# A change to a kernel

A Trainium2 kernel in Tile for eight cores. Each change is traced through the code before it is run; then its result is given, and at the end why.

## The inputs

From the reference program:

~~~python
kernel_name = 'mk_flamingo_gated_d2_seqx_r8_aba2fa'
~~~

The reference program's inputs, by name, type and shape, before any split over the cores:

~~~text
x: bfloat16 [4, 256, 256]
ctx_1024: bfloat16 [4, 256, 128]
g_xattn: bfloat16 [2]
g_ffn: bfloat16 [2]
L0_xattn_Wq: bfloat16 [128, 128]
L0_xattn_bq: bfloat16 [128]
L0_xattn_Wk: bfloat16 [128, 128]
L0_xattn_bk: bfloat16 [128]
L0_ffn_gate_w: bfloat16 [1408, 256]
L0_ffn_down_w: bfloat16 [256, 704]
L0_ffn_gate_norm_w: bfloat16 [256]
L0_ffn_down_norm_w: bfloat16 [704]
L1_xattn_Wq: bfloat16 [256, 2048]
L1_xattn_Wk: bfloat16 [128, 2048]
L1_xattn_Wv: bfloat16 [128, 2048]
L1_xattn_Wo: bfloat16 [2048, 256]
L1_xattn_gq: bfloat16 [128]
L1_xattn_gk: bfloat16 [128]
L1_ffn_gate_w: bfloat16 [64, 256]
L1_ffn_gu_w: bfloat16 [64, 128, 256]
L1_ffn_dp_w: bfloat16 [64, 256, 64]
L1_ffn_sh_gate_w: bfloat16 [64, 256]
L1_ffn_sh_up_w: bfloat16 [64, 256]
L1_ffn_sh_down_w: bfloat16 [256, 64]
L1_ffn_sh_gate1_w: bfloat16 [1, 256]
~~~

## The kernel

This version passes the check below.

~~~python
import math
from concourse import mybir
import concourse.bass as bass
F32 = mybir.dt.float32
F16 = mybir.dt.float16
BF = mybir.dt.bfloat16
I32 = mybir.dt.int32
ACT = mybir.ActivationFunctionType
ALU = mybir.AluOpType
AX = mybir.AxisListType
OFF = 192.0
HOFF = 1536.0
EPS = 1e-5
LNEXP, SILU = "natural_log_exp_and_others", "silu_and_others"
def input_shard_spec():
    every = ("core_a", "core_b", "hbm")
    return {
        "x": (("core_a", "core_b"), "hbm", None),
        "ctx_1024": (("core_a", "core_b"), None, None),
        "L1_ffn_gu_w": (every, None, None),
        "L1_ffn_dp_w": (every, None, None),
    }
def kernel(tc, ins, outs):
    E = mybir.EngineType
    with tc.sbuf_pool(name="sb", bufs=1) as sb, tc.sbuf_pool(name="wk", bufs=1, reuse_waits="tile") as wk, \
            tc.psum_pool(name="psum", bufs=1) as pp, tc.tile_pool(name="dram", bufs=1, space=bass.MemoryType.DRAM) as dp:
        with tc.manual_schedule(engines={E.PE, E.Activation, E.DVE, E.Pool, E.SP}):
            body(tc, ins, outs, sb, wk, pp, dp)
def body(tc, ins, outs, sb, wk, pp, dp):
    nc = tc.nc
    V, S, G, T = nc.vector, nc.scalar, nc.gpsimd, nc.tensor
    def ps(name, dtype=F32, tag="c"):
        return pp.tile([128, 512 if dtype == F32 else 1024], dtype, name=name, tag=tag, bufs=1 if tag == "acc" else 3)
    def work(name, shape, tag, bufs, dtype=BF):
        return wk.tile(shape, dtype, name=name, tag=tag, bufs=bufs)
    def tile(name, shape, dtype=BF):
        return sb.tile(shape, dtype, name=name)
    def load(q, name, shape, src, dtype=BF):
        t = sb.tile(shape, dtype, name=name)
        q.dma_start(out=t[:], in_=src)
        return t
    def small(name, n=1, dtype=F32):
        return sb.tile([128, n], dtype, name=name)
    def const(name, val):
        t = sb.tile([128, 1], F32, name=name)
        V.memset(t[:], val)
        return t
    aux = pp.tile([128, 512], F32, name="aux", tag="aux", bufs=1)
    ident = tile("ident", [128, 128])
    V.memset(ident[:], 1.0)
    dummy = tile("dummy", [128, 128])
    V.memset(dummy[:], 0.0)
    G.affine_select(out=ident[:], in_=ident[:], compare_op=ALU.is_equal, fill=0.0, base=0,
                    pattern=[[-1, 128]], channel_multiplier=1)
    def warm(n, tag=None):
        o = ps("wm", F32, tag)[:, 384:512] if tag else aux[:, 384:512]
        for _ in range(n):
            T.matmul(o, dummy[:], dummy[:], start=True, stop=True)
    ctxn = load(nc.sync, "ctxn", [128, 2, 128], ins["ctx_1024"][:].rearrange("o (k p) c -> p (o k) c", p=128))
    wq0 = load(S, "wq0", [128, 128], ins["L0_xattn_Wq"][:])
    wk0 = load(nc.sync, "wk0", [128, 128], ins["L0_xattn_Wk"][:])
    gun = load(nc.sync, "gun", [128, 8, 256], ins["L1_ffn_gu_w"][:].rearrange("e p h -> p e h"))
    xt = load(S, "xt", [128, 256], ins["x"][:].rearrange("o t d -> (o t) d"))
    gw = load(nc.sync, "gw", [128, 11, 256], ins["L0_ffn_gate_w"][:].rearrange("(a p) h -> p a h", p=128))
    ga = tile("ga", [128, 2])
    gb = tile("gb", [128, 2])
    with nc.allow_non_contiguous_dma(reason="small vectors"):
        bq0 = load(G, "bq0", [128, 1], ins["L0_xattn_bq"][:].rearrange("(p o) -> p o", o=1))
        G.dma_start(out=ga[:], in_=ins["g_xattn"][:].partition_broadcast(128))
    dw = load(nc.sync, "dw", [128, 2, 704], ins["L0_ffn_down_w"][:].rearrange("(a p) i -> p a i", p=128))
    wk1 = load(nc.sync, "wk1", [128, 2048], ins["L1_xattn_Wk"][:])
    dpn = tile("dpn", [128, 2, 8, 64])
    for j in range(2):
        nc.sync.dma_start(out=dpn[:, j], in_=ins["L1_ffn_dp_w"][:].rearrange("e (p j) i -> p j e i", j=2)[:, j])
    with nc.allow_non_contiguous_dma(reason="small vectors"):
        G.dma_start(out=gb[:], in_=ins["g_ffn"][:].partition_broadcast(128))
        gn1 = load(G, "gn1", [128, 256], ins["L0_ffn_gate_norm_w"][:].partition_broadcast(128))
        gn2 = load(G, "gn2", [128, 704], ins["L0_ffn_down_norm_w"][:].partition_broadcast(128))
        gq = load(G, "gq", [128, 1], ins["L1_xattn_gq"][:].rearrange("(p o) -> p o", o=1))
        gk = load(G, "gk", [128, 1], ins["L1_xattn_gk"][:].rearrange("(p o) -> p o", o=1))
    wq1 = load(nc.sync, "wq1", [128, 2, 2048], ins["L1_xattn_Wq"][:].rearrange("(k p) f -> p k f", p=128))
    wv1 = load(nc.sync, "wv1", [128, 2048], ins["L1_xattn_Wv"][:])
    wo1 = load(nc.sync, "wo1", [128, 16, 256], ins["L1_xattn_Wo"][:].rearrange("(k p) f -> p k f", p=128))
    rtn = tile("rtn", [128, 256])
    nc.sync.dma_start(out=rtn[0:64, :], in_=ins["L1_ffn_gate_w"][:])
    nc.sync.dma_start(out=rtn[64:65, :], in_=ins["L1_ffn_sh_gate1_w"][:])
    shn = tile("shn", [128, 256])
    nc.sync.dma_start(out=shn[0:64, :], in_=ins["L1_ffn_sh_gate_w"][:])
    nc.sync.dma_start(out=shn[64:128, :], in_=ins["L1_ffn_sh_up_w"][:])
    sdn = load(nc.sync, "sdn", [128, 2, 64], ins["L1_ffn_sh_down_w"][:].rearrange("(p j) i -> p j i", j=2))
    ones = tile("ones", [128, 1])
    V.memset(ones[:], 1.0)
    moff = tile("moff", [128, 1])
    V.memset(moff[:], -OFF)
    twos = tile("twos", [128, 1])
    V.memset(twos[:], 2.0)
    mone = tile("mone", [128, 1])
    V.memset(mone[:], -1.0)
    onesf = tile("onesf", [128, 128], F32)
    V.memset(onesf[:], 1.0)
    c_zero = const("c_zero", 0.0)
    c_eps = const("c_eps", EPS)
    FK = (1.0 + EPS) ** -0.5
    c_eps2 = const("c_eps2", EPS * EPS / (1.0 + EPS))
    c_epsd = const("c_epsd", 128.0 * EPS)
    c_f1q = const("c_f1q", math.log(FK * 127e5))
    c_f2q = const("c_f2q", 0.5 * math.log(704.0) + math.log(127e5))
    c_off = const("c_off", -OFF)
    c_poff = const("c_poff", OFF)
    identf = tile("identf", [128, 128], F32)
    V.tensor_copy(identf[:], ident[:])
    identh = tile("identh", [128, 128], F16)
    V.tensor_copy(identh[:], ident[:])
    selk = tile("selk", [32, 16])
    V.tensor_tensor(selk[:], ident[0:32, 0:16], ident[0:32, 16:32], ALU.add)
    def transpose(out, in_, k=128):
        T.transpose(out, in_, {F32: identf, F16: identh, BF: ident}[in_.dtype][0:k, 0:k])
    act_set, act = S.preload_act_table_set, S.activation
    def rsqrt(name, src, bias, scale=1.0, n=1, outs=()):
        l = small(name + "_l", n)
        act(l[:], src, ACT.Ln, bias=bias[:], scale=scale)
        res = []
        for i, c in enumerate(outs or (c_zero,)):
            r = small(name + str(i), n)
            act(r[:], l[:], ACT.Exp, bias=c[:], scale=-0.5)
            res.append(r)
        return res if outs else res[0]
    def stats(name, src):
        st = small(name + "_st", 6)
        V.bn_stats(st[:], src)
        mv = small(name + "_mv", 2)
        V.bn_aggr(mv[:], st[:])
        return mv
    act_set(LNEXP)
    gwf = gw[:].rearrange("p a h -> p (a h)")
    dwf = dw[:].rearrange("p a i -> p (a i)")
    asum = small("asum", 4)
    gr = [work("gr", [128, 1408], "f28", 3) for _ in range(2)]
    grd = work("grd", [128, 1408], "f28", 3)
    def sum_w(col, w, start):
        for i in range(w.shape[1] // 128):
            T.matmul(aux[:, col:col + 1], w[:, i * 128:(i + 1) * 128], mone[:], start=(start and i == 0), stop=False)
    def sum_r(col, r, stop):
        for i in range(r.shape[1] // 128):
            T.matmul(aux[:, col:col + 1], r[:, i * 128:(i + 1) * 128], twos[:], start=False, stop=(stop and i == 10))
    def mean_mm(col, j):
        T.matmul(aux[:, col:col + 1], onesf[:], asum[:, j:j + 1], start=True, stop=True)
    def mean_of(name, col, numel):
        mean = small(name + "_m")
        V.tensor_scalar(mean[:], aux[:, col:col + 1], 1.0 / numel, 1e-5, ALU.mult, ALU.max)
        return mean
    def tanh_of(name, g):
        t = small(name, 2)
        act(t[:], g[:], ACT.Exp, bias=c_zero[:], scale=2.0)
        def add():
            V.tensor_scalar(t[:], t[:], 1.0, None, ALU.add)
        def inv():
            V.reciprocal(t[:], t[:])
        def last():
            V.tensor_scalar(t[:], t[:], -2.0, 1.0, ALU.mult, ALU.add)
        return t, (add, inv, last)
    kr = work("kr", [128, 16, 256], "kr8", 1)
    sqk = {}
    pks = {}
    def kpm(hp, tag="p"):
        pks[hp] = ps("pk", F32, tag)
        for i in range(2):
            hh = hp * 2 + i
            T.matmul(pks[hp][:, i * 256:(i + 1) * 256], wk1[:, hh * 128:(hh + 1) * 128], ctxT[:], start=True, stop=True)
    def kps(hp):
        S.copy(kr[:, hp * 2:hp * 2 + 2, :].rearrange("p a k -> p (a k)"), pks[hp][:])
        sqk[hp] = work("sqk", [128, 512], "k8", 8)
    def ksq(hp, sq=G):
        kf = kr[:, hp * 2:hp * 2 + 2, :].rearrange("p a k -> p (a k)")
        sq.tensor_tensor(sqk[hp][:], kf, kf, ALU.mult)
    def kq(hp):
        for i in range(2):
            for kt in range(2):
                col = 272 + kt * 16 + hp * 2 + i
                T.matmul(aux[:, col:col + 1], sqk[hp][:, i * 256 + kt * 128:i * 256 + (kt + 1) * 128], ones[:, 0:1],
                         start=True, stop=True)
    rkT = tile("rkT", [32, 256])
    rkb = tile("rkb", [128, 2, 2, 16])
    gg = small("gg")
    def rk_split(rk):
        rk3 = rk[:].rearrange("p (k h) -> p k h", k=2)
        V.tensor_copy(rkb[:, :, 0, :], rk3)
        V.tensor_tensor(rkb[:, :, 1, :], rk3, rkb[:, :, 0, :], ALU.subtract)
    def rk_tr():
        p = ps("rkp", BF, "acc")
        for kt in range(2):
            transpose(p[0:32, kt * 128:(kt + 1) * 128], rkb[:, kt, :, :].rearrange("p a h -> p (a h)"))
        V.tensor_copy(rkT[:], p[0:32, 0:256])
    pbt = {}
    def kn_alloc():
        return work("kT", [128, 16, 256], "big8", 1)
    def kn_pe(hp, tag="c"):
        pbt[hp] = ps("pb", F32, tag)
        for i in range(2):
            hh = hp * 2 + i
            T.matmul(pbt[hp][:, i * 256:(i + 1) * 256], selk[:, hh:hh + 1].to_broadcast([32, 128]), rkT[:], start=True, stop=True)
    def kn_v(hp, pool=False):
        dst = kT[:, hp * 2:hp * 2 + 2, :].rearrange("p a k -> p (a k)")
        src = kr[:, hp * 2:hp * 2 + 2, :].rearrange("p a k -> p (a k)")
        if pool:
            pbs = work("pbs", [128, 512], "f2k", 3, F32)
            S.activation(pbs[:], pbt[hp][:], ACT.Copy, scale=gg[:])
            G.tensor_tensor(dst, src, pbs[:], ALU.mult)
        else:
            V.scalar_tensor_tensor(dst, src, gg[:], pbt[hp][:], ALU.mult, ALU.mult)
    def kn(hp, pool=False, tag="c"):
        kn_pe(hp, tag)
        kn_v(hp, pool)
    stage = tile("stage", [128, 3072])
    wall = tile("wall", [128, 8, 3072])
    def st_gu_t(k, tag):
        p = ps("gup", BF, tag)
        for e in range(8):
            transpose(p[:, e * 128:(e + 1) * 128], gun[:, e, k * 128:(k + 1) * 128])
        def copy():
            dst = stage[:, k * 1024:(k + 1) * 1024].rearrange("p (q g e i) -> p q g e i", q=4, g=2, e=2)
            src = p[:].rearrange("p (q e g i) -> p q g e i", q=4, e=2, g=2)
            for g in range(2):
                S.copy(dst[:, :, g], src[:, :, g])
        return copy
    def st_dp_t(tag):
        p = ps("dpp", BF, tag)
        for q in range(4):
            for j in range(2):
                transpose(p[:, (q * 2 + j) * 128:(q * 2 + j + 1) * 128], dpn[:, j, 2 * q:2 * q + 2, :].rearrange("p e i -> p (e i)"))
        return lambda: S.copy(stage[:, 2048:3072], p[:])
    def send():
        with tc.collective(replica_groups=[list(range(8))], shared_outs=[wall[:]], sems=1) as cc:
            (recv,) = cc.sems
            inc = cc.remote_dma_broadcast_einops(wall[:], stage[:], remote_sem=recv, repeat="R p f -> S p R f")
            cc.wait_inc(recv, inc, acquire=[wall[:]])
    rtT = tile("rtT", [128, 2, 66])
    shT = tile("shT", [128, 2, 128])
    sdT = tile("sdT", [64, 256])
    def router_w():
        p = ps("rtp", BF, "p")
        for k in range(2):
            transpose(p[:, k * 66:k * 66 + 65], rtn[0:65, k * 128:(k + 1) * 128], 65)
            transpose(p[:, 256 + k * 128:256 + (k + 1) * 128], shn[:, k * 128:(k + 1) * 128])
        for j in range(2):
            transpose(p[0:64, 512 + j * 128:512 + (j + 1) * 128], sdn[:, j, :])
        V.tensor_copy(rtT[:, :, 0:65], p[:, 0:132].rearrange("p (k e) -> p k e", k=2)[:, :, 0:65])
        V.tensor_copy(shT[:].rearrange("p k e -> p (k e)"), p[:, 256:512])
        V.tensor_copy(sdT[:], p[0:64, 512:768])
    vv = {}
    def v_prep(kt, c, eng, tag="c"):
        if not vv:
            vv[0] = tile("vv", [128, 2, 2048])
        pv = ps("pv", F32, tag)
        T.matmul(pv[:], ctxT[:, kt * 128:(kt + 1) * 128], wv1[:, c * 512:(c + 1) * 512], start=True, stop=True)
        (S.copy if eng is S else V.tensor_copy)(vv[0][:, kt, c * 512:(c + 1) * 512], pv[:])
    warm(16)
    p = ps("ctp", BF)
    for k in range(2):
        transpose(p[:, k * 128:(k + 1) * 128], ctxn[:, k, :])
    warm(3)
    ctxT = tile("ctxT", [128, 256])
    V.tensor_copy(ctxT[:], p[:, 0:256])
    pa = ps("pa")
    T.matmul(pa[:, 0:128], wq0[:], wk0[:], start=True, stop=True)
    T.matmul(pa[:, 128:129], wk0[:], bq0[:], start=True, stop=True)
    warm(4)
    a_hi = tile("a_hi", [128, 128])
    a_lo = tile("a_lo", [128, 128])
    V.tensor_copy(a_hi[:], pa[:, 0:128])
    V.tensor_tensor(a_lo[:], pa[:, 0:128], a_hi[:], ALU.subtract)
    u0 = small("u0")
    V.tensor_copy(u0[:], pa[:, 128:129])
    pt = ps("pt")
    T.matmul(pt[:, 0:256], a_hi[:], ctxT[:], start=True, stop=False)
    warm(1)
    T.matmul(pt[:, 0:256], a_lo[:], ctxT[:], start=False, stop=True)
    warm(6)
    mv0 = stats("ln0", xt[:])
    r0 = rsqrt("ln0_r", mv0[:, 1:2], c_eps)
    t_hi = tile("t_hi", [128, 256])
    t_lo = tile("t_lo", [128, 256])
    V.tensor_scalar(t_hi[:], pt[:, 0:256], u0[:], None, ALU.add)
    V.scalar_tensor_tensor(t_lo[:], pt[:, 0:256], u0[:], t_hi[:], ALU.add, ALU.subtract)
    tha, tha_steps = tanh_of("tha", ga)
    for f in tha_steps:
        f()
    pe = []
    for m in range(2):
        e = ps("pe")
        pe.append(e)
        T.matmul(e[:, 0:256], t_hi[:, m * 128:(m + 1) * 128], ctxT[:], start=True, stop=False)
    for m in range(2):
        T.matmul(pe[m][:, 0:256], t_lo[:, m * 128:(m + 1) * 128], ctxT[:], start=False, stop=True)
    sgu = [st_gu_t(0, "acc"), st_gu_t(1, "c")]
    nmx = small("nmx", 2)
    z0 = small("z0", 2)
    rz0 = small("rz0", 2)
    p0 = work("p0", [128, 2, 256], "f2k", 3, F32)
    p0b = work("p0b", [128, 2, 256], "f2k", 3, F32)
    pT0 = work("pT0", [128, 2, 256], "f2k", 3, F32)
    for m in range(2):
        V.tensor_reduce(nmx[:, m:m + 1], pe[m][:, 0:256], AX.X, ALU.max, negate=True)
        act(p0[:, m, :], pe[m][:, 0:256], ACT.Exp, bias=nmx[:, m:m + 1], accum_out=z0[:, m:m + 1])
    xn0 = tile("xn0", [128, 256], F32)
    V.tensor_scalar(xn0[:], xt[:], mv0[:, 0:1], r0[:], ALU.subtract, ALU.mult)
    V.tensor_scalar(gr[0][:], gwf[:, 0:1408], 0.0, None, ALU.max)
    px0 = ps("px0", F32, "p")
    for k in range(2):
        transpose(px0[:, k * 128:(k + 1) * 128], xn0[:, k * 128:(k + 1) * 128])
    xnT = tile("xnT", [128, 2, 128], F32)
    sum_w(304, gwf, True)
    sgu[0]()
    pp0 = []
    for m in range(2):
        V.reciprocal(rz0[:, m:m + 1], z0[:, m:m + 1])
        V.tensor_scalar(p0b[:, m, :], p0[:, m, :], rz0[:, m:m + 1], tha[:, 0:1], ALU.mult, ALU.mult)
        t = ps("pp0", F32, "p")
        pp0.append(t)
    for m in range(2):
        for n in range(2):
            transpose(pp0[m][:, n * 128:(n + 1) * 128], p0b[:, m, n * 128:(n + 1) * 128])
        if m == 0:
            V.tensor_scalar(gr[1][:], gwf[:, 1408:2816], 0.0, None, ALU.max)
            V.tensor_copy(xnT[:].rearrange("p k t -> p (k t)"), px0[:, 0:256])
            sum_r(304, gr[0], False)
    sum_r(304, gr[1], True)
    V.tensor_copy(asum[:, 2:3], aux[:, 304:305])
    kpm(0)
    thb, thb_steps = tanh_of("thb", gb)
    sgu[1]()
    for m in range(2):
        V.tensor_copy(pT0[:, :, m * 128:(m + 1) * 128], pp0[m][:, 0:256].rearrange("p (n m) -> p n m", n=2))
    V.tensor_scalar(grd[:], dwf, 0.0, None, ALU.max)
    px = ps("px")
    def px_half(m):
        for k in range(2):
            T.matmul(px[:, m * 128:(m + 1) * 128], xnT[:, k, :], pT0[:, k, m * 128:(m + 1) * 128], start=(k == 0), stop=(k == 1))
    def unoff(eng, dst, src):
        if eng is S:
            S.activation(dst, src, ACT.Identity, bias=c_off[0:src.shape[0], :])
        else:
            V.tensor_scalar(dst, src, OFF, None, ALU.subtract)
    gq0 = work("gq0", [128, 2816], "big8", 1)
    dq0 = tile("dq0", [128, 1408])
    gwT = tile("gwT", [128, 2, 1408])
    dwT = tile("dwT", [128, 6, 256])
    def gw_tr(k, a0, a1, tag):
        p = ps("gtp", BF, tag)
        for a in range(a0, a1):
            transpose(p[:, (a - a0) * 128:(a - a0 + 1) * 128], gq0[:, a * 256 + k * 128:a * 256 + k * 128 + 128])
        return lambda: V.tensor_scalar(gwT[:, k, a0 * 128:a1 * 128], p[:, 0:(a1 - a0) * 128], OFF - 1.0, OFF + 1.0, ALU.max, ALU.min)
    NG = 1536
    kps(0)
    ksq(0)
    mean_mm(306, 2)
    kpm(1)
    kps(1)
    ksq(1)
    gmean = mean_of("tg", 306, 1408 * 256)
    px_half(0)
    px_half(1)
    thb_steps[0]()
    ginv = small("ginv")
    V.reciprocal(ginv[:], gmean[:])
    thb_steps[1]()
    V.tensor_scalar(gq0[:, 0:NG], gwf[:, 0:NG], ginv[:], OFF, ALU.mult, ALU.add)
    S.activation(gq0[:, NG:2816], gwf[:, NG:2816], ACT.Identity, bias=c_poff[:], scale=ginv[:])
    ev0 = gw_tr(0, 0, 6, "c")
    ev1 = gw_tr(1, 0, 6, "c")
    kpm(2)
    x1 = tile("x1", [128, 256], F32)
    V.tensor_tensor(x1[:], px[:, 0:256], xt[:], ALU.add)
    sum_w(305, dwf, True)
    sum_r(305, grd, True)
    ev2 = gw_tr(0, 6, 11, "c")
    ev3 = gw_tr(1, 6, 11, "p")
    mv1 = stats("ln1", x1[:])
    y1 = tile("y1", [128, 256], F32)
    V.scalar_tensor_tensor(y1[:], x1[:], mv1[:, 0:1], gn1[:], ALU.subtract, ALU.mult)
    V.tensor_copy(asum[:, 3:4], aux[:, 305:306])
    mean_mm(310, 3)
    kps(2)
    ksq(2)
    f1q, = rsqrt("f1", mv1[:, 1:2], c_eps2, outs=(c_f1q,))
    act_set(SILU)
    warm(8, "acc")
    def absmax(name, y):
        am = small(name + "_am")
        V.tensor_reduce(am[:], y, AX.X, ALU.max, apply_absolute_value=True)
        return am
    def quant(name, am, y, n, fq):
        ra = small(name + "_ra")
        V.reciprocal(ra[:], am[:])
        qs = small(name + "_qs")
        V.tensor_scalar(qs[:], ra[:], 127.0, fq[:], ALU.mult, ALU.min)
        q = tile(name + "_q", [128, n], F16)
        V.tensor_scalar(q[:], y, qs[:], HOFF, ALU.mult, ALU.add)
        return q
    am1 = absmax("q1", y1[:])
    dmean = mean_of("td", 310, 704 * 256)
    ev0()
    dinv = small("dinv")
    V.reciprocal(dinv[:], dmean[:])
    S.activation(dq0[:], dwf, ACT.Identity, bias=c_poff[:], scale=dinv[:])
    kpm(3)
    kps(3)
    ksq(3)
    q1 = quant("q1", am1, y1[:], 256, f1q)
    p = ps("q1p", F16, "acc")
    for k in range(2):
        transpose(p[:, k * 128:(k + 1) * 128], q1[:, k * 128:(k + 1) * 128])
    ev1()
    q1T = tile("q1T", [128, 2, 128])
    V.tensor_scalar(q1T[:].rearrange("p k t -> p (k t)"), p[:, 0:256], HOFF, None, ALU.subtract)
    for k in range(2):
        T.matmul(aux[:, 311:312], q1T[:, k, :], moff[:], start=(k == 0), stop=(k == 1))
    gm2 = small("gm2")
    c1a = small("c1a")
    V.tensor_scalar(c1a[:], am1[:], f1q[:], 127.0, ALU.mult, ALU.max)
    V.tensor_scalar(gm2[:], gmean[:], 1e-5 / 127.0 ** 2, None, ALU.mult)
    ev2()
    c1n = small("c1n")
    V.scalar_tensor_tensor(c1n[:], aux[:, 311:312], c1a[:], gm2[:], ALU.mult, ALU.mult)
    c1 = small("c1")
    V.tensor_tensor(c1[:], c1a[:], gm2[:], ALU.mult)
    nsq = small("nsq")
    V.tensor_copy(nsq[:], aux[:, 311:312])
    ev3()
    pgu = [(ps("pg"), ps("pu", F32, "p")) for c in range(2)]
    def gate_up(c, g):
        col = g * 704 + c * 352
        for k in range(2):
            T.matmul(pgu[c][g][:, 0:352], q1T[:, k, :], gwT[:, k, col:col + 352], start=(k == 0), stop=(k == 1))
    h = work("h", [128, 704], "f28", 3, F32)
    sg0 = work("sg0", [128, 704], "f28", 3, F32)
    gate_up(0, 0)
    gate_up(1, 0)
    for c in range(2):
        cs = slice(c * 352, (c + 1) * 352)
        act(sg0[:, cs], pgu[c][0][:, 0:352], ACT.Silu, bias=c1n[:], scale=c1[:])
    act_set(LNEXP)
    gate_up(0, 1)
    gate_up(1, 1)
    kpm(4)
    kpm(5)
    kpm(6, "c")
    e3 = small("e3")
    V.tensor_tensor(e3[:], c1[:], c1[:], ALU.mult)
    V.tensor_scalar(dq0[:], dq0[:], OFF - 1.0, OFF + 1.0, ALU.max, ALU.min)
    V.reciprocal(e3[:], e3[:])
    ssh = small("ssh", 2)
    hj = tile("hj", [128, 704])
    y2 = work("y2", [128, 704], "f28", 3, F32)
    c0, c1s = slice(0, 352), slice(352, 704)
    V.scalar_tensor_tensor(h[:, c0], pgu[0][1][:, 0:352], nsq[:], sg0[:, c0], ALU.add, ALU.mult)
    G.tensor_tensor(y2[:, c0], h[:, c0], gn2[:, c0], ALU.mult)
    V.scalar_tensor_tensor(h[:, c1s], pgu[1][1][:, 0:352], nsq[:], sg0[:, c1s], ALU.add, ALU.mult)
    for i, cs in enumerate((c0, c1s)):
        S.activation(hj[:, cs], h[:, cs], ACT.Square, bias=c_zero[:], accum_out=ssh[:, i:i + 1])
    V.tensor_scalar(e3[:], e3[:], 704.0 * EPS, None, ALU.mult)
    V.tensor_tensor(y2[:, c1s], h[:, c1s], gn2[:, c1s], ALU.mult)
    b2 = small("b2")
    V.tensor_tensor(b2[:], ssh[:, 0:1], e3[:], ALU.add)
    am2 = absmax("q2", y2[:])
    f2q, = rsqrt("f2", ssh[:, 1:2], b2, outs=(c_f2q,))
    dtps = []
    for j0, j1 in ((0, 4), (4, 6)):
        pw = ps("dtp", BF, "c")
        dtps.append(pw)
        for j in range(j0, j1):
            w = 128 if j < 5 else 64
            for a in range(2):
                transpose(pw[0:w, (j - j0) * 256 + a * 128:(j - j0) * 256 + a * 128 + 128],
                          dq0[:, a * 704 + j * 128:a * 704 + j * 128 + w])
    unoff(S, dwT[:, 0:4, :].rearrange("p j h -> p (j h)"), dtps[0][:])
    kps(4)
    ksq(4)
    kps(5)
    kps(6)
    kpm(7)
    kps(7)
    warm(16)
    q2 = quant("q2", am2, y2[:], 704, f2q)
    p = ps("q2p", F16, "acc")
    for j in range(6):
        w = 128 if j < 5 else 64
        transpose(p[0:w, j * 128:(j + 1) * 128], q2[:, j * 128:j * 128 + w])
    warm(6)
    d2 = small("d2")
    V.tensor_scalar(d2[:], am2[:], f2q[:], 127.0, ALU.mult, ALU.max)
    thb_steps[2]()
    unoff(V, dwT[:, 4, :], dtps[1][:, 0:256])
    unoff(V, dwT[0:64, 5, :], dtps[1][0:64, 256:512])
    dmt = small("dmt")
    V.tensor_scalar(dmt[:], dmean[:], thb[:, 0:1], 1e-5 / 127.0 ** 2, ALU.mult, ALU.mult)
    q2T = tile("q2T", [128, 6, 128])
    V.tensor_scalar(q2T[:, 0:5, :].rearrange("p j t -> p (j t)"), p[:, 0:640], HOFF, None, ALU.subtract)
    V.tensor_scalar(q2T[0:64, 5, :], p[0:64, 640:768], HOFF, None, ALU.subtract)
    d2t = small("d2t")
    V.tensor_scalar(d2t[:], d2[:], dmt[:], None, ALU.mult)
    V.scalar_tensor_tensor(gg[:], gq[:], 128.0 ** 0.5, gk[:], ALU.mult, ALU.mult)
    pd = ps("pd")
    for j in range(6):
        w = 128 if j < 5 else 64
        T.matmul(pd[:, 0:256], q2T[0:w, j, :], dwT[0:w, j, :], start=(j == 0), stop=(j == 5))
    ksq(5, V)
    ksq(6, V)
    ksq(7, V)
    for hp in range(8):
        kq(hp)
    sdp = st_dp_t("c")
    x2 = tile("x2", [128, 256], F32)
    V.scalar_tensor_tensor(x2[:], pd[:, 0:256], d2t[:], x1[:], ALU.mult, ALU.add)
    rk = rsqrt("rk", aux[:, 272:304], c_epsd, n=32)
    def ln_T(name, src, fill=(None, None, None)):
        mv = stats(name, src)
        r = rsqrt(name + "_r", mv[:, 1:2], c_eps)
        if fill[0]:
            fill[0]()
        xn = tile(name + "_n", [128, 256])
        V.tensor_scalar(xn[:], src, mv[:, 0:1], r[:], ALU.subtract, ALU.mult)
        p = ps(name + "_p", BF)
        for k in range(2):
            transpose(p[:, k * 128:(k + 1) * 128], xn[:, k * 128:(k + 1) * 128])
        if fill[1]:
            fill[1]()
        o = tile(name + "_T", [128, 2, 128])
        V.tensor_copy(o[:].rearrange("p k t -> p (k t)"), p[:, 0:256])
        return o
    def fill0():
        rk_split(rk)
    def fill1():
        rk_tr()
        kn_pe(0, "c")
    x2T = ln_T("ln2", x2[:], (fill0, fill1))
    kT = kn_alloc()
    kn_v(0)
    acc = pp.tile([128, 512], F32, name="acc", tag="acc", bufs=1)
    qb, rq, psc, nb, P, Pn, ptps, PTs, pos, obs, qsq = ({} for _ in range(11))
    mx = small("mx", 16)
    nb = small("nb", 16)
    z = small("z", 16)
    rz = small("rz", 16)
    def att_q(a, eng=S, sq=G):
        pq = ps("pq")
        for i in range(4):
            hh = a * 4 + i
            for k in range(2):
                T.matmul(pq[:, i * 128:(i + 1) * 128], wq1[:, k, hh * 128:(hh + 1) * 128], x2T[:, k, :],
                         start=(k == 0), stop=(k == 1))
        qb[a] = work("qb", [128, 512], "qb", 4)
        (S.copy if eng is S else V.tensor_copy)(qb[a][:], pq[:])
        qsq[a] = work("qsq", [128, 512], "a", 10)
        sq.tensor_tensor(qsq[a][:], qb[a][:], qb[a][:], ALU.mult)
    def att_r(a):
        for i in range(4):
            T.matmul(aux[:, 256 + a * 4 + i:257 + a * 4 + i], qsq[a][:, i * 128:(i + 1) * 128], ones[:, 0:1], start=True, stop=True)
        rq[a] = rsqrt("rq%d" % a, aux[:, 256 + a * 4:260 + a * 4], c_epsd, n=4)
    def att_s(g):
        psc[g] = ps("psc", F32, "p")
        for i in range(2):
            hh = g * 2 + i
            T.matmul(psc[g][:, i * 256:(i + 1) * 256], qb[hh // 4][:, (hh % 4) * 128:(hh % 4 + 1) * 128], kT[:, hh, :],
                     start=True, stop=True)
    def att_m(g):
        V.tensor_reduce(mx[:, g * 2:g * 2 + 2], psc[g][:].rearrange("p (a k) -> p a k", a=2), AX.X, ALU.max)
    def att_n(g):
        c = (g % 2) * 2
        V.scalar_tensor_tensor(nb[:, g * 2:g * 2 + 2], mx[:, g * 2:g * 2 + 2], -1.0, rq[g // 2][:, c:c + 2], ALU.mult, ALU.mult)
    def att_e(g):
        P[g] = work("P", [128, 2, 256], "a", 10)
        for i in range(2):
            hh = g * 2 + i
            act(P[g][:, i, :], psc[g][:, i * 256:(i + 1) * 256], ACT.Exp, bias=nb[:, hh:hh + 1],
                scale=rq[hh // 4][:, hh % 4:hh % 4 + 1], accum_out=z[:, hh:hh + 1])
    def att_z(g):
        Pn[g] = work("Pn", [128, 2, 256], "a", 10)
        V.reciprocal(rz[:, g * 2:g * 2 + 2], z[:, g * 2:g * 2 + 2])
        hh = g * 2
        V.tensor_scalar(Pn[g][:, 0, :], P[g][:, 0, :], rz[:, hh:hh + 1], None, ALU.mult)
        if g < 7:
            G.tensor_tensor(Pn[g][:, 1, :], P[g][:, 1, :], rz[:, hh + 1:hh + 2].to_broadcast([128, 256]), ALU.mult)
        else:
            V.tensor_scalar(Pn[g][:, 1, :], P[g][:, 1, :], rz[:, hh + 1:hh + 2], None, ALU.mult)
    def att_t(g):
        ptps[g] = ps("ptp", BF)
        for i in range(2):
            for kt in range(2):
                transpose(ptps[g][:, (i * 2 + kt) * 128:(i * 2 + kt + 1) * 128], Pn[g][:, i, kt * 128:(kt + 1) * 128])
    def att_c(g):
        PTs[g] = work("PT", [128, 4, 128], "a", 10)
        V.tensor_copy(PTs[g][:].rearrange("p k t -> p (k t)"), ptps[g][:, 0:512])
    def att_a(g):
        pos[g] = ps("po")
        for i in range(2):
            hh = g * 2 + i
            for kt in range(2):
                T.matmul(pos[g][:, i * 128:(i + 1) * 128], vv[0][:, kt, hh * 128:(hh + 1) * 128], PTs[g][:, i * 2 + kt, :],
                         start=(kt == 0), stop=(kt == 1))
    def att_b(g):
        obs[g] = work("ob", [128, 256], "ob", 4)
        S.copy(obs[g][:], pos[g][:, 0:256])
    def att_w(g):
        for i in range(2):
            hh = g * 2 + i
            T.matmul(acc[:, 0:256], obs[g][:, i * 128:(i + 1) * 128], wo1[:, hh, :], start=(hh == 0), stop=(hh == 15))
    att_q(0, S, V)
    att_s(0)
    att_r(0)
    att_m(0)
    kn(1)
    att_n(0)
    att_q(1, S, G)
    att_s(1)
    kn(2)
    att_e(0)
    sdp()
    send()
    att_s(2)
    kn(3)
    v_prep(0, 0, S)
    for g in range(11):
        if g == 3:
            att_r(2)
        if g == 5:
            att_r(3)
        if 1 <= g <= 8:
            att_t(g - 1)
        if g < 7:
            att_m(g + 1)
        if 1 <= g <= 8:
            att_c(g - 1)
        if 0 < g < 8:
            att_e(g)
        if g == 0:
            att_r(1)
        if g < 7:
            att_n(g + 1)
        if g < 8:
            att_z(g)
        if 2 <= g <= 9:
            att_a(g - 2)
            att_b(g - 2)
        if 1 <= g and g + 2 < 8:
            att_s(g + 2)
        if 3 <= g:
            att_w(g - 3)
        if g == 0:
            v_prep(1, 0, V)
        if g < 4:
            kn(g + 4, g > 0)
        if g == 1:
            att_q(2)
        if g == 3:
            att_q(3)
        if g in (1, 3, 5):
            v_prep(0, (g + 1) // 2, S)
        if g in (2, 4, 6):
            v_prep(1, g // 2, V)
        if g == 7:
            router_w()
        if g == 8 or g == 9:
            warm(4)
    x3 = tile("x3", [128, 256], F32)
    V.scalar_tensor_tensor(x3[:], acc[:, 0:256], tha[:, 1:2], x2[:], ALU.mult, ALU.add)
    warm(6)
    x3T = ln_T("ln3", x3[:], (lambda: warm(16), lambda: warm(3)))
    act_set(SILU)
    pl = ps("pl")
    for k in range(2):
        T.matmul(pl[:, 0:65], x3T[:, k, :], rtT[:, k, 0:65], start=(k == 0), stop=(k == 1))
    m1, m2, sgt, mgu = {}, {}, {}, {}
    def moe_gu(r):
        pg, pu = ps("mg", F32, "p"), ps("mu")
        for dst, g in ((pg, 0), (pu, 1)):
            for q in range(4):
                for k in range(2):
                    off = k * 1024 + q * 256 + g * 128
                    T.matmul(dst[:, q * 128:(q + 1) * 128], wall[:, r, off:off + 128], x3T[:, k, :],
                             start=(k == 0), stop=(k == 1))
        sgt[r] = work("sg", [128, 512], "a", 10)
        act(sgt[r][:], pg[:], ACT.Silu, bias=c_zero[:])
        mgu[r] = pu
    def moe_m1(r):
        m1[r] = work("m1", [128, 512], "k8", 8)
        V.tensor_tensor(m1[r][:], sgt[r][:], mgu[r][:], ALU.mult)
    def moe_m2(r):
        m2[r] = work("m2", [128, 512], "a", 10)
        V.tensor_tensor(m2[r][:], m1[r][:], wb[:, r * 512:(r + 1) * 512], ALU.mult)
    def moe_dp(r):
        for q in range(4):
            T.matmul(acc[:, 0:256], m2[r][:, q * 128:(q + 1) * 128], wall[:, r, 2048 + q * 256:2048 + (q + 1) * 256],
                     start=False, stop=(r == 7 and q == 3))
    psh = ps("shg")
    for g in range(2):
        for k in range(2):
            T.matmul(psh[0:64, g * 128:(g + 1) * 128], shT[:, k, g * 64:(g + 1) * 64], x3T[:, k, :],
                     start=(k == 0), stop=(k == 1))
    m8 = small("m8", 8)
    V.max(m8[:], pl[:, 0:64])
    nm = small("nm")
    V.tensor_scalar(nm[:], m8[:, 0:1], -0.5, None, ALU.mult)
    tt = small("tt", 65)
    act(tt[:, 64:65], pl[:, 64:65], ACT.Tanh, bias=c_zero[:], scale=0.5)
    act(tt[:, 0:64], pl[:, 0:64], ACT.Tanh, bias=nm[:], scale=0.5)
    sgs = tile("sgs", [64, 128])
    act(sgs[:], psh[0:64, 0:128], ACT.Silu, bias=c_zero[0:64, :])
    den = small("den", 64)
    V.tensor_scalar(den[:], tt[:, 0:64], -1.0, 1.0, ALU.mult, ALU.add)
    V.reciprocal(den[:], den[:])
    ex = small("ex", 64)
    V.scalar_tensor_tensor(ex[:], tt[:, 0:64], 1.0, den[:], ALU.add, ALU.mult)
    exm = small("exm", 64)
    zs = small("zs")
    V.scalar_tensor_tensor(exm[:], pl[:, 0:64], m8[:, 7:8], ex[:], ALU.is_ge, ALU.mult, accum_out=zs[:])
    ms = tile("ms", [64, 128], F32)
    V.tensor_tensor(ms[:], sgs[:], psh[0:64, 128:256], ALU.mult)
    V.reciprocal(zs[:], zs[:])
    wr = small("wr", 65, BF)
    V.tensor_scalar(wr[:, 0:64].rearrange("t (b a) -> t a b", b=2), exm[:].rearrange("t (a b) -> t a b", b=2), zs[:], None, ALU.mult)
    V.tensor_scalar(wr[:, 64:65], tt[:, 64:65], 0.5, 0.5, ALU.mult, ALU.add)
    moe_gu(0)
    moe_gu(1)
    moe_m1(0)
    p = ps("wrp", BF)
    transpose(p[0:65, 0:128], wr[:])
    moe_gu(2)
    wrT = tile("wrT", [65, 128])
    V.tensor_copy(wrT[:], p[0:65, 0:128])
    wd = dp.tile([2, 4096], BF, name="wd")
    nc.sync.dma_start(out=wd[:].rearrange("b (a t) -> (b a) t", t=128), in_=wrT[0:64, :])
    wb = work("wb", [128, 4096], "kr8", 1)
    for c in range(4):
        for b in range(2):
            (G if b else nc.sync).dma_start(out=wb[b * 64:(b + 1) * 64, c * 1024:(c + 1) * 1024],
                                            in_=wd[b, c * 1024:(c + 1) * 1024].partition_broadcast(64))
    moe_m1(1)
    pw = ps("shw")
    T.matmul(pw[0:64, 0:128], ident[0:65, 64:65].to_broadcast([65, 64]), wrT[:], start=True, stop=True)
    moe_gu(3)
    msw = tile("msw", [64, 128])
    V.tensor_tensor(msw[:], ms[:], pw[0:64, 0:128], ALU.mult)
    moe_m1(2)
    moe_gu(4)
    T.matmul(acc[:, 0:256], msw[:], sdT[:], start=True, stop=False)
    moe_m1(3)
    moe_gu(5)
    moe_m1(4)
    moe_gu(6)
    moe_m1(5)
    moe_gu(7)
    moe_m1(6)
    moe_m2(0)
    moe_dp(0)
    moe_m1(7)
    moe_m2(1)
    moe_dp(1)
    for r in range(2, 8):
        moe_m2(r)
        moe_dp(r)
    xo = tile("xo", [128, 256])
    V.scalar_tensor_tensor(xo[:].rearrange("t (p j) -> t p j", j=2), acc[:, 0:256].rearrange("t (j p) -> t p j", j=2),
                           thb[:, 1:2], x3[:].rearrange("t (p j) -> t p j", j=2), ALU.mult, ALU.add)
    every = tile("every", [128, 8, 256])
    with tc.collective(replica_groups=[list(range(8))], shared_outs=[every[:]], sems=2) as cc:
        incs = [cc.remote_dma_broadcast_einops(every[i * 64:(i + 1) * 64], xo[i * 64:(i + 1) * 64, :], remote_sem=cc.sems[i],
                                               repeat="R p f -> S p R f") for i in range(2)]
        for i in range(2):
            cc.wait_inc(cc.sems[i], incs[i], acquire=[every[i * 64:(i + 1) * 64]])
    for i in range(2):
        nc.sync.dma_start(out=outs[0][:].rearrange("b (h p) d -> p (b h) d", p=128)[i * 64:(i + 1) * 64], in_=every[i * 64:(i + 1) * 64])
~~~

## The check

Each version is built for the chip and then run in the instruction-level simulator with its race detector on. The run must end, and the outputs must be finite and agree with the reference within bounds. A version can fail by a data race, a semaphore race, a deadlock, NaN or inf, wrong values, a read of memory that it has not written, or a refusal by the build. The simulator fills memory that was never written with NaN and refuses most reads of bytes that still belong to an earlier tile. Tile gives a tile its slot at its first write; tiles of one tag take their slots in the order in which the code first writes them, while other ready work may be reordered; a deadlock over slots is found when the kernel is built.

## Change 1, to the kernel above

~~~diff
--- before.py
+++ after.py
@@ -304,7 +304,6 @@
         act(p0[:, m, :], pe[m][:, 0:256], ACT.Exp, bias=nmx[:, m:m + 1], accum_out=z0[:, m:m + 1])
     xn0 = tile("xn0", [128, 256], F32)
     V.tensor_scalar(xn0[:], xt[:], mv0[:, 0:1], r0[:], ALU.subtract, ALU.mult)
-    V.tensor_scalar(gr[0][:], gwf[:, 0:1408], 0.0, None, ALU.max)
     px0 = ps("px0", F32, "p")
     for k in range(2):
         transpose(px0[:, k * 128:(k + 1) * 128], xn0[:, k * 128:(k + 1) * 128])
@@ -320,22 +319,19 @@
     for m in range(2):
         for n in range(2):
             transpose(pp0[m][:, n * 128:(n + 1) * 128], p0b[:, m, n * 128:(n + 1) * 128])
-        if m == 0:
-            V.tensor_scalar(gr[1][:], gwf[:, 1408:2816], 0.0, None, ALU.max)
-            V.tensor_copy(xnT[:].rearrange("p k t -> p (k t)"), px0[:, 0:256])
-            sum_r(304, gr[0], False)
-    sum_r(304, gr[1], True)
-    V.tensor_copy(asum[:, 2:3], aux[:, 304:305])
-    kpm(0)
+    V.tensor_copy(xnT[:].rearrange("p k t -> p (k t)"), px0[:, 0:256])
+    G.tensor_scalar(grd[:], dwf, 0.0, None, ALU.max)
     thb, thb_steps = tanh_of("thb", gb)
     sgu[1]()
+    px = ps("px")
     for m in range(2):
         V.tensor_copy(pT0[:, :, m * 128:(m + 1) * 128], pp0[m][:, 0:256].rearrange("p (n m) -> p n m", n=2))
-    V.tensor_scalar(grd[:], dwf, 0.0, None, ALU.max)
-    px = ps("px")
-    def px_half(m):
         for k in range(2):
             T.matmul(px[:, m * 128:(m + 1) * 128], xnT[:, k, :], pT0[:, k, m * 128:(m + 1) * 128], start=(k == 0), stop=(k == 1))
+    for i in range(2):
+        V.tensor_scalar(gr[i][:], gwf[:, i * 1408:(i + 1) * 1408], 0.0, None, ALU.max)
+        sum_r(304, gr[i], i == 1)
+    V.tensor_copy(asum[:, 2:3], aux[:, 304:305])
     def unoff(eng, dst, src):
         if eng is S:
             S.activation(dst, src, ACT.Identity, bias=c_off[0:src.shape[0], :])
@@ -351,37 +347,32 @@
             transpose(p[:, (a - a0) * 128:(a - a0 + 1) * 128], gq0[:, a * 256 + k * 128:a * 256 + k * 128 + 128])
         return lambda: V.tensor_scalar(gwT[:, k, a0 * 128:a1 * 128], p[:, 0:(a1 - a0) * 128], OFF - 1.0, OFF + 1.0, ALU.max, ALU.min)
     NG = 1536
-    kps(0)
-    ksq(0)
     mean_mm(306, 2)
-    kpm(1)
-    kps(1)
-    ksq(1)
+    x1 = tile("x1", [128, 256], F32)
+    V.tensor_tensor(x1[:], px[:, 0:256], xt[:], ALU.add)
     gmean = mean_of("tg", 306, 1408 * 256)
-    px_half(0)
-    px_half(1)
-    thb_steps[0]()
+    st1 = small("st1", 6)
+    V.bn_stats(st1[:], x1[:])
     ginv = small("ginv")
     V.reciprocal(ginv[:], gmean[:])
-    thb_steps[1]()
+    mv1 = small("mv1", 2)
+    V.bn_aggr(mv1[:], st1[:])
+    kpm(0)
+    kps(0)
     V.tensor_scalar(gq0[:, 0:NG], gwf[:, 0:NG], ginv[:], OFF, ALU.mult, ALU.add)
     S.activation(gq0[:, NG:2816], gwf[:, NG:2816], ACT.Identity, bias=c_poff[:], scale=ginv[:])
+    kpm(1)
     ev0 = gw_tr(0, 0, 6, "c")
     ev1 = gw_tr(1, 0, 6, "c")
     kpm(2)
-    x1 = tile("x1", [128, 256], F32)
-    V.tensor_tensor(x1[:], px[:, 0:256], xt[:], ALU.add)
     sum_w(305, dwf, True)
     sum_r(305, grd, True)
+    ksq(0)
     ev2 = gw_tr(0, 6, 11, "c")
     ev3 = gw_tr(1, 6, 11, "p")
-    mv1 = stats("ln1", x1[:])
+    thb_steps[0]()
     y1 = tile("y1", [128, 256], F32)
     V.scalar_tensor_tensor(y1[:], x1[:], mv1[:, 0:1], gn1[:], ALU.subtract, ALU.mult)
-    V.tensor_copy(asum[:, 3:4], aux[:, 305:306])
-    mean_mm(310, 3)
-    kps(2)
-    ksq(2)
     f1q, = rsqrt("f1", mv1[:, 1:2], c_eps2, outs=(c_f1q,))
     act_set(SILU)
     warm(8, "acc")
@@ -398,14 +389,17 @@
         V.tensor_scalar(q[:], y, qs[:], HOFF, ALU.mult, ALU.add)
         return q
     am1 = absmax("q1", y1[:])
+    thb_steps[1]()
+    V.tensor_copy(asum[:, 3:4], aux[:, 305:306])
+    mean_mm(310, 3)
+    ev0()
     dmean = mean_of("td", 310, 704 * 256)
-    ev0()
     dinv = small("dinv")
     V.reciprocal(dinv[:], dmean[:])
     S.activation(dq0[:], dwf, ACT.Identity, bias=c_poff[:], scale=dinv[:])
+    kps(1)
+    ksq(1)
     kpm(3)
-    kps(3)
-    ksq(3)
     q1 = quant("q1", am1, y1[:], 256, f1q)
     p = ps("q1p", F16, "acc")
     for k in range(2):
@@ -474,9 +468,10 @@
                 transpose(pw[0:w, (j - j0) * 256 + a * 128:(j - j0) * 256 + a * 128 + 128],
                           dq0[:, a * 704 + j * 128:a * 704 + j * 128 + w])
     unoff(S, dwT[:, 0:4, :].rearrange("p j h -> p (j h)"), dtps[0][:])
-    kps(4)
-    ksq(4)
-    kps(5)
+    for i in range(2, 6):
+        kps(i)
+        if i < 5:
+            ksq(i, G if i < 4 else V)
     kps(6)
     kpm(7)
     kps(7)
~~~

### Trace

1. The hunks, in order.
   - Hunk 1 drops the early `gr[0]` relu (SBUF tag "f28").
   - Hunk 2 drops the `gr[1]` relu, both `sum_r(304, …)` and `kpm(0)` from that place. It moves the `xnT` copy and sends `grd` to Pool. It inlines the `px` matmuls (PSUM tag "c") and rebuilds `gr`/`sum_r` after them.
   - Hunk 3 moves `kpm(0)`, `kps(0)`, `kpm(1)`, `ksq(0)`, `x1` and `mv1` (with a new `st1`), and drops `kps(2)`, `ksq(2)` and `px_half`. PSUM tags are "p" and "c", and bank `aux`.
   - Hunk 4 moves `mean_mm(310, 3)` and `ev0()`, puts `kps(1)`, `ksq(1)` before `kpm(3)`, and drops `kps(3)`, `ksq(3)`.
   - Hunk 5 turns the late `kps(4)`, `ksq(4)`, `kps(5)` into a loop over `range(2, 6)`.

2. `grd` on Pool: does the operand fit? `G.tensor_scalar(grd[:], dwf, 0.0, None, ALU.max)` has SBUF on both sides, [128, 1408]. The Trainium skill's PSUM page bars Pool from PSUM, and none is touched here. Tag "f28" has 3 slots. The first writes become `grd`, `gr[0]`, `gr[1]`, which fills exactly three. `h`, `sg0`, `y2` follow after the `sum_r` reads of all three. Closed.

3. Accumulation in `aux`: does another first matmul clear the bits of column 304 mid-group? `sum_w(304, gwf, True)` opens the group. Then come transposes into `px0`'s neighbours `pp0`, and `px` matmuls in a "c" bank. Then `sum_r(304, gr[i], i == 1)` runs 11 matmuls per half, and the last one (i == 10 of the second half) stops. `mean_mm(306, 2)` starts only afterwards, and no `warm` into `aux` falls between. `sum_w(305)` and `sum_r(305)` are adjacent, and `mean_mm(310, 3)` comes after `asum[:, 3:4]` is copied. No group is cut.

4. `px`: the half m reads `pT0[:, k, m * 128:(m + 1) * 128]`, written by the copy just above for the same m, and `xnT`, whose copy now stands before the loop. Trips m = 0 and m = 1 both have writers first. `x1` reads `px[:, 0:256]` after both. `st1` feeds `mv1`, which `y1` and `f1q` read later. `px_half` has no remaining caller. Names hold.

5. Tag "c" (3 slots): `pe0`, `pe1`, `gup` for k = 1, `px`, then `gtp` three times. `pe0` and `pe1` are freed by the Exp calls, `gup` by `sgu[1]()`, and `px` by the `x1` add, which now precedes the `gtp` writes. The three `gtp` fit. The two `pg` reuse slots freed by `ev0`, `ev1`, both earlier on DVE than `q1T` is made. Closed.

6. Tag "p" (3 slots): first writes in code order are `px0`, `pp0[0]`, `pp0[1]`, `pks[0]`, `pks[1]`, `pks[2]`, `gtp` (ev3), `pks[3]`, `pu` 0, `pu` 1, `pks[4]`, `pks[5]`, `pks[7]` (`kpm(6, "c")` is elsewhere). The first three are freed by the `xnT` and `pT0` copies, so `pks[0]`, `pks[1]`, `pks[2]` get slots. `gtp` needs one back: `kps(0)` is issued on ScalarE before it. `pks[3]` needs one back: `kps(1)` stands before `kpm(3)`. Up to here no stall.

7. State after `kpm(3)`: `pks[2]`, `gtp`, `pks[3]` hold the three slots. `ev3()` frees `gtp`. Who frees `pks[2]` and `pks[3]`? Only `kps(2)` and `kps(3)` read them, and both now sit in `for i in range(2, 6):`, after `unoff(S, dwT[:, 0:4, :]…, dtps[0][:])`. So from here until that loop only one slot of "p" turns over.

8. One slot by hand. `gate_up(0, 1)` writes `pu` 0 in the slot of `gtp`. `gate_up(1, 1)` needs `pu` 0 released: the DVE line `h[:, c0]` reads it, and its inputs `sg0[:, c0]` and `nsq` do not depend on later PE work. `pu` 1 follows in the same slot, freed by the `h[:, c1s]` line. If the pool insisted on strict rotation, `pu` 0 would already wait for `pks[2]`; with any free slot it passes. Then `kpm(4)` takes that slot. All three are now `pks[2]`, `pks[3]`, `pks[4]`.

9. `kpm(5)` needs a fourth. Its candidates are released by `kps(2)`, `kps(3)` or `kps(4)`, all in the late loop. On ScalarE those stand behind `unoff(S, …, dtps[0][:])`. That read needs `transpose(pw[0:w, …], dq0…)` on PE, which the code issues after `kpm(4)`, `kpm(5)`, `kpm(6, "c")`. The circle is: PE `kpm(5)` waits for ScalarE `kps(2)`; ScalarE is held at `unoff`; `unoff` waits for PE `dtp`; `dtp` is behind `kpm(5)`.

10. Could reordering break the circle? `kps(2)` has its data early, so a free scheduler could lift it above `unoff`. The body runs under `tc.manual_schedule(engines={E.PE, E.Activation, E.DVE, E.Pool, E.SP})`, which names both engines, so written order is the natural reading. The PSUM page states that ScalarE's queue is strict FIFO, and that matmuls start and complete in program order. Compared with the earlier text, `kps(2)` and `kps(3)` drained before `pu` 0, so `pks[4]` and `pks[5]` had room. The removal is what tips the count from three to four.

11. Remaining places. `sqk` in tag "k8" has 8 slots for 8 tiles. In the loop `ksq(4, V)` follows `kps(4)`, and `ksq(5, V)` stays later, so each `sqk` has one writer before `kq`. `thb_steps` 0, 1, 2 keep their order on DVE. Nothing else shows a fault.

12. Weighing. Values, operands and accumulation groups hold. The cycle of step 9 is met on every schedule that keeps the written order, and the slot check at build time should find it. The only escape is a lifted `kps(2)`. The forecast is a deadlock over the slots of tag "p".

Verdict before the run: it deadlocks (chance of passing: 6 in 100).

### Result

The version deadlocked.

~~~text
concourse.bass_interp.DeadlockException: Deadlock detected!
Tile pk_539 (needed by I-540, InstMatmult from kernel.py::169) is waiting for a slot of tag 'p' of pool 'psum' (bufs=3); all of that tag's slots are held by pk_421, pk_490, pk_536.
If the tiles on a line above must be live at the same time, raise bufs= for their tag or give some of them another tag.
Core 0, ins I-541, InstMatmult from kernel.py::169 deadlocked waiting for instruction I-540, InstMatmult from kernel.py::169 to start in instruction I-541
Core 0, ins I-543, InstMatmult from kernel.py::169 deadlocked waiting for instruction I-541, InstMatmult from kernel.py::169 to start in instruction I-543
Core 0, ins I-568, InstMatmult from kernel.py::117 deadlocked waiting for instruction I-544, InstMatmult from kernel.py::169 to start in instruction I-568
Core 0, ins I-568, InstMatmult from kernel.py::117 deadlocked waiting for instruction I-543, InstMatmult from kernel.py::169 to start in instruction I-568
Core 0, ins I-569, InstMatmult from kernel.py::117 deadlocked waiting for instruction I-568, InstMatmult from kernel.py::117 to start in instruction I-569
Core 0, ins I-570, InstMatmult from kernel.py::117 deadlocked waiting for instruction I-569, InstMatmult from kernel.py::117 to start in instruction I-570
Core 0, ins I-570, InstMatmult from kernel.py::117 deadlocked waiting for instruction I-568, InstMatmult from kernels/tile_own_6
~~~

## Trying a fix

Step 9 of the trace found this: `pk_421`, `pk_490`, `pk_536` are `pks[2]`, `pks[3]`, `pks[4]`, and `pk_539` (I-540) is `pks[5]` in `kpm(5)`. The repair must issue `kps(2)` and `kps(3)` ahead of `unoff`; before `kpm(4)` both slots come back in time.

~~~diff
--- before.py
+++ after.py
@@ -437,4 +437,6 @@
     gate_up(0, 1)
     gate_up(1, 1)
+    kps(2)
+    kps(3)
     kpm(4)
     kpm(5)
@@ -470,5 +472,6 @@
     unoff(S, dwT[:, 0:4, :].rearrange("p j h -> p (j h)"), dtps[0][:])
     for i in range(2, 6):
-        kps(i)
+        if i > 3:
+            kps(i)
         if i < 5:
             ksq(i, G if i < 4 else V)
~~~

Both copies need only matmuls issued earlier on PE, so the slots of `pks[2]` and `pks[3]` return before `unoff` and `kpm(4)`, `kpm(5)` can take them; `kps(4)` and `kps(5)` later free room for `kpm(7)`. Tag "k8" still has eight tiles, and `ksq(2)`, `ksq(3)` still follow their copies. The risk is a later fault that the deadlock hid, since nothing past the build had run; tags "c" and "f28" recount cleanly. Chance of passing: 88 in 100.

The patched version passed the check.

The run confirms that the patch cures the fault for the check; the patched version was not run on a chip. It gives up the late place of `kps(2)` and `kps(3)`; both `ksq` calls stay late. "The repair must issue `kps(2)` and `kps(3)` ahead" is false: by count, one of them early leaves three tiles for three slots, untested here. "Tag "k8" still has eight tiles" counts only `sqk`; `m1` uses the tag later.

## Why change 1 failed

The rule that decides the case is that a slot stays held until its tile's readers are done; the message, which names three holders, gives it together with the code's written order. Before the change the early `kps(2)` and `kps(3)` protected `kpm(5)`: only tiles 4 and 5 lacked a reader ahead of `unoff`, so two tiles competed for three slots.

On a chip. The build stops while the instructions are being ordered, so no program exists and nothing reaches a chip.

The trace in hindsight. Steps 7 to 9 decided it: the lost early readers, the single slot left turning, and the closed circle at `kpm(5)`.

Step 10 is false in "tips the count from three to four". Recounted, the `pks` tiles with no reader ahead of `unoff` at `kpm(5)` go from two (4, 5) to four (2, 3, 4, 5).

Step 8 left strict rotation open, and step 10 took `manual_schedule` to keep written order as the natural reading. The deadlock bears both out: PE matmuls wait for the one before to start, `kps(2)` was not lifted, and the three holders are all `pk` tiles, so the one free slot had carried both `pu` tiles before `pks[4]` took it.

Step 12 is too narrow in "The only escape is a lifted `kps(2)`": by count, a lifted `kps(3)` would have freed a slot for `kpm(5)` as well. The patched version issues both early, so its run does not test either alone.

To carry over. When a change delays the reads that free a tag's slots under a manual schedule, count the unread tiles at each later first write, and check whether the delayed readers stand behind an instruction that needs work issued after that write.
